# Causal convolution phase of the conv-plus-GRU kernel: half-array matmuls straight from the Toeplitz matrices instead of block-diagonal copies

A Trainium2 kernel in raw Bass, reviewed for correctness before it was run.

## The reference

~~~python
import numpy as np
import jax
import jax.numpy as jnp
def _softmax(x, axis=-1):
    return jax.nn.softmax(x, axis=axis)
def _gelu(x):
    return jax.nn.gelu(x, approximate=True)
def _silu(x):
    return jax.nn.silu(x)
def _sigmoid(x):
    return jax.nn.sigmoid(x)
def _layernorm(x, axis=-1, eps=1e-05):
    m = jnp.mean(x, axis=axis, keepdims=True)
    v = jnp.var(x, axis=axis, keepdims=True)
    return (x - m) / jnp.sqrt(v + eps)
def _scatter_add(tgt, idx, src, axis=0):
    return tgt.at[idx].add(src)
def _segment_sum(src, seg, n):
    return jax.ops.segment_sum(src, seg, n)
kernel_name = 'mk_cond_resid_d2_seqx_r4_56b5e0'
def setup_inputs(seed: int=0):
    np.random.seed(seed)
    _w = jnp.asarray
    def _rec_inputs():
        import jax
        import jax.numpy as jnp
        _rk = jax.random.key(seed)
        x = -0.000125 + 0.9999 * jax.random.normal(jax.random.fold_in(_rk, 1), (128, 64, 512), jnp.float32)
        _lenS = 64 - jax.random.randint(jax.random.fold_in(_rk, 7), (128,), 0, max(1, 64 // 4) + 1, jnp.int32)
        _lenS2 = 64 - jax.random.randint(jax.random.fold_in(_rk, 8), (128,), 0, max(1, 64 // 4) + 1, jnp.int32)
        cond_2048 = 0.000782532 + 0.100527 * jax.random.normal(jax.random.fold_in(_rk, 11), (128, 512), jnp.float32)
        return (x, cond_2048)
    x, cond_2048 = _rec_inputs()
    def _L0_cond_setup():
        import jax, jax.numpy as jnp
        import numpy as np
        key = jax.random.key(seed)
        k1, k2, k3 = jax.random.split(key, 3)
        B, L, D, K = (4, 1024, 512, 4)
        x = jax.random.normal(k1, (B, L, D), dtype=jnp.float32)
        w = jax.random.normal(k2, (K, 1, D), dtype=jnp.float32) * 0.1
        b = jax.random.normal(k3, (D,), dtype=jnp.float32) * 0.1
        return {'x': x, 'w': w, 'b': b}
    _L0_cond_all = _L0_cond_setup()
    _L0_cond_in = {k: v for k, v in _L0_cond_all.items() if k in ('b',)}
    del _L0_cond_all
    def _L1_cond_setup():
        import jax, jax.numpy as jnp
        import numpy as np
        B, T, D = (16, 128, 512)
        key = jax.random.key(seed)
        k0, k1, k2, k3 = jax.random.split(key, 4)
        scale = 1.0 / np.sqrt(D)
        return {'initial_state': jax.random.normal(k0, (B, D), jnp.float32), 'inputs': jax.random.normal(k1, (B, T, D), jnp.float32), 'W_ih': jax.random.normal(k2, (D, 3 * D), jnp.float32) * scale, 'W_hh': jax.random.normal(k3, (D, 3 * D), jnp.float32) * scale, 'b_ih': jnp.zeros((3 * D,), jnp.float32), 'b_hh': jnp.zeros((3 * D,), jnp.float32)}
    _L1_cond_all = _L1_cond_setup()
    _L1_cond_in = {k: v for k, v in _L1_cond_all.items() if k in ('W_ih', 'W_hh', 'b_ih', 'b_hh')}
    del _L1_cond_all
    return {'x': x, 'cond_2048': cond_2048, 'L0_cond_b': _L0_cond_in['b'], 'L1_cond_W_ih': _L1_cond_in['W_ih'], 'L1_cond_W_hh': _L1_cond_in['W_hh'], 'L1_cond_b_ih': _L1_cond_in['b_ih'], 'L1_cond_b_hh': _L1_cond_in['b_hh']}
def reference(x, cond_2048, L0_cond_b, L1_cond_W_ih, L1_cond_W_hh, L1_cond_b_ih, L1_cond_b_hh):
    import jax
    import jax.numpy as jnp
    def _L0_cond_ref(x, w, b):
        import jax, jax.numpy as jnp
        import numpy as np
        K = w.shape[0]
        D = x.shape[-1]
        y = jax.lax.conv_general_dilated(x, w, window_strides=(1,), padding=[(K - 1, 0)], feature_group_count=D, dimension_numbers=('NWC', 'WIO', 'NWC'))
        return y + b
    def _L1_cond_ref(initial_state, inputs, W_ih, W_hh, b_ih, b_hh):
        import jax, jax.numpy as jnp
        import numpy as np
        B, T, D = (16, 128, 512)
        def cell(h, x):
            gi = x @ W_ih + b_ih
            gh = h @ W_hh + b_hh
            i_r, i_z, i_n = jnp.split(gi, 3, axis=-1)
            h_r, h_z, h_n = jnp.split(gh, 3, axis=-1)
            r = jax.nn.sigmoid(i_r + h_r)
            z = jax.nn.sigmoid(i_z + h_z)
            n = jnp.tanh(i_n + r * h_n)
            h_new = (1.0 - z) * n + z * h
            return (h_new, h_new)
        xs = jnp.swapaxes(inputs, 0, 1)
        _, hs = jax.lax.scan(cell, initial_state, xs)
        return jnp.swapaxes(hs, 0, 1)
    x = x + _L0_cond_ref(x, cond_2048[:, None, :], L0_cond_b)
    x = x + _L1_cond_ref(cond_2048, x, L1_cond_W_ih, L1_cond_W_hh, L1_cond_b_ih, L1_cond_b_hh)
    return x
_drawn_inputs = setup_inputs
def setup_inputs(seed=0):
    import zlib
    import numpy as np
    out = dict(_drawn_inputs(seed))
    spreads = {'L1_cond_b_ih': (0.0, 0.1), 'L1_cond_b_hh': (0.0, 0.272)}
    factors = {}
    for name, (base, spread) in spreads.items():
        noise = np.random.default_rng([zlib.crc32(name.encode()), seed]).standard_normal(out[name].shape)
        drawn = base * np.exp(spread * noise) if base else spread * noise
        out[name] = jnp.asarray(drawn.astype(out[name].dtype))
    for name, factor in factors.items():
        out[name] = (out[name] * factor).astype(out[name].dtype)
    return out
~~~

## The kernel before

This version passed the check below.

~~~python
from contextlib import ExitStack
import concourse.bass as bass
from concourse import mybir
P = 128
F32 = mybir.dt.float32
F32R = mybir.dt.float32r
ALU = mybir.AluOpType
ACT = mybir.ActivationFunctionType
KW = 4
RING = 4
SLICE = 32
PIECE = 8
BANK = 512
def conv_residual_gru(
    nc: bass.Bass,
    x: bass.AP,
    taps: bass.AP,
    conv_b: bass.AP,
    w_ih: bass.AP,
    w_hh: bass.AP,
    b_ih: bass.AP,
    b_hh: bass.AP,
    out: bass.AP,
):
    B, T, D = x.shape
    K = taps.shape[0]
    NG = w_ih.shape[1]
    assert B == P and 2 * T == P and NG == 3 * D and D == 4 * P == BANK and K >= T and taps.shape[1] == D
    KB = D // P
    CH = D // (2 * P)
    GROUPS = P // SLICE
    PIECES = SLICE // PIECE
    NPIECE = CH * GROUPS * PIECES
    QUAD = 32
    QUADS = P // QUAD
    BPAIRS = BANK // P
    NBANK = CH * P // BPAIRS
    PBANKS = PIECE // BPAIRS
    STRIPS = P // SLICE
    def x_strip(k, q):
        c, g = k // 2, k % 2 * 2 + q // 2
        return c * 2 * P + q % 2 * P + g * SLICE
    R, Z, N = 0, D, 2 * D
    GROUP_BANKS = NBANK // (CH * GROUPS)
    GCOLS = T * 2 * SLICE
    xres = nc.dram_tensor("xres", [2, KB, B, T, 2 * SLICE], F32, kind="Internal").ap()
    top = [2048]
    def place(name, cols, dtype=F32, parts=P):
        t = nc.alloc_sbuf_tensor_at(name, [parts, cols], dtype, offset=top[0])
        top[0] += cols * KW
        return t
    x0_at = top[0]
    x_sb = [place(f"x_sb{c}", B * P) for c in range(CH)]
    x1_at = x0_at + B * P * KW
    toep1_at = top[0]
    top[0] += T * P * KW
    diag_at = top[0]
    diag = [place(f"diag{n}", PIECE * P) for n in range(2)]
    conv_bias = place("conv_bias", D)
    ident = place("ident", P + T)
    window_at = top[0]
    window = place("window", P + T, F32R)
    in_matrix = place("in_matrix", T)
    taps_at = top[0]
    taps_hi, taps_lo = (place(n, CH * P, F32R) for n in ("taps_hi", "taps_lo"))
    toep0_at = top[0]
    top[0] = toep1_at
    toep_span = place("toep_span", (toep0_at - toep1_at) // KW + T * P)
    to_toep0 = (toep0_at - toep1_at) // KW
    toep = [toep_span[:, to_toep0:to_toep0 + T * P], toep_span[:, 0:T * P]]
    stage_at = top[0]
    stages = [place("stage0", GCOLS)]
    assert top[0] <= nc.SBUF_PARTITION_SIZE_BYTES - 64
    QUARTER = B // 4
    assert QUARTER * P == GCOLS
    top[0] = x1_at + 3 * GCOLS * KW
    stages.append(place("stage1", GCOLS))
    assert top[0] == toep1_at
    top[0] = toep0_at
    stages.append(place("stage2", GCOLS))
    assert T * P // 2 == GCOLS and GROUPS == 4
    top[0] = x0_at
    kept = place("kept", GROUPS * GCOLS)
    top[0] = x0_at + (GROUPS - 1) * GCOLS * KW
    stages.append(place("stage3", GCOLS))
    assert top[0] <= x1_at
    top[0] = stage_at
    taps_sb = place("taps_sb", CH * P)
    taps_plus = place("taps_plus", CH * P)
    lag0_row = place("lag0_row", 1)
    top[0] = taps_at
    h = place("h", D)
    assert top[0] <= toep0_at
    top[0] = window_at
    x0_stored = place("x0_stored", D // 2)
    assert top[0] <= taps_at
    top[0] = toep0_at
    raw = [place(f"w_{name}_raw", KB * NG) for name in ("ih", "hh")]
    assert top[0] <= stage_at + GCOLS * KW
    top[0] = x1_at
    hi, lo = [], []
    for name in ("ih", "hh"):
        hi.append(place(f"w_{name}_hi", KB * NG, F32R))
        lo.append(place(f"w_{name}_lo", KB * NG, F32R))
    assert top[0] <= diag_at
    top[0] = diag_at
    hT_hi, hT_lo, xT_hi, xT_lo = (place(n, D, F32R) for n in ("hT_hi", "hT_lo", "xT_hi", "xT_lo"))
    x0_kept = place("x0_kept", D // 2)
    assert top[0] <= diag_at + (2 * PIECE * P + D) * KW
    top[0] = toep0_at
    bias_ih, bias_hh, bias_rz = place("bias_ih", NG), place("bias_hh", NG), place("bias_rz", N)
    xT = place("xT", D)
    x_quads1, x_quads2, xt0 = place("x_quads1", D), place("x_quads2", D), place("xt0", D)
    assert top[0] <= toep0_at + KB * NG * KW
    out_t0, out_t1 = place("out_t0", D), place("out_t1", D)
    pre_r, pre_z, r, z, n_gate = (place(n, D) for n in ("pre_r", "pre_z", "r", "z", "n_gate"))
    new_h, new_x, reset_h, pre_n = (place(n, D) for n in ("new_h", "new_x", "reset_h", "pre_n"))
    h_less_n = place("h_less_n", D)
    assert top[0] <= stage_at + GCOLS * KW
    top[0] = x0_at
    xt1, xt2, xt3 = (place(f"xt{n}", D) for n in (1, 2, 3))
    x_quads0, x_quads3 = place("x_quads0", D), place("x_quads3", D)
    out_t2, out_t3 = place("out_t2", D), place("out_t3", D)
    assert top[0] <= x0_at + GCOLS * KW
    xt = [xt0, xt1, xt2, xt3]
    x_quads = [x_quads0, x_quads1, x_quads2, x_quads3]
    out_t = [out_t0, out_t1, out_t2, out_t3]
    def stage(g):
        if g >= GROUPS:
            return kept[:, (g - GROUPS) * GCOLS:(g - GROUPS + 1) * GCOLS]
        return stages[g][:, :]
    ctx = ExitStack()
    with ctx:
        bank = [ctx.enter_context(nc.psum_tensor(f"bank{n}", [P, BANK], F32)) for n in range(8)]
        ps_r, ps_z, ps_in, ps_hn, _, ps_hT = bank[:6]
        ps_x0 = (bank[4], ps_hn)
        def sem(name):
            return ctx.enter_context(nc.semaphore(name))
        taps_loaded = sem("taps_loaded")
        lag0_row_set = sem("lag0_row_set")
        taps_plus_ready = sem("taps_plus_ready")
        taps_hi_ready = sem("taps_hi_ready")
        taps_lo_ready = sem("taps_lo_ready")
        window_ready = sem("window_ready")
        in_matrix_set = sem("in_matrix_set")
        x_loaded = [sem(f"x_loaded{c}") for c in range(CH)]
        shift_done = sem("shift_done")
        toep_even_ready = sem("toep_even_ready")
        toep_odd_ready = sem("toep_odd_ready")
        bias_loaded = sem("bias_loaded")
        diag_zeroed = sem("diag_zeroed")
        ident_set = sem("ident_set")
        diag_ready = sem("diag_ready")
        conv_done = sem("conv_done")
        stage_ready = sem("stage_ready")
        xres_stored = [sem(f"xres_stored{g}") for g in range(CH * GROUPS)]
        group0_stored = [sem(f"group0_stored{n}") for n in range(2)]
        group1_stored = [sem(f"group1_stored{n}") for n in range(2)]
        early_stored = sem("early_stored")
        raw_loaded = [sem(f"raw_loaded_{name}") for name in ("ih", "hh")]
        w_hi_ready = sem("w_hi_ready")
        w_lo_ready = sem("w_lo_ready")
        w_lo_pool_ready = sem("w_lo_pool_ready")
        h0_loaded = sem("h0_loaded")
        x0_stored_loaded = sem("x0_stored_loaded")
        x0_kept_ready = sem("x0_kept_ready")
        bias_ih_loaded = sem("bias_ih_loaded")
        bias_hh_loaded = sem("bias_hh_loaded")
        bias_rz_ready = sem("bias_rz_ready")
        xt_loaded = [sem(f"xt_loaded{n}") for n in range(RING)]
        x_quads_loaded = [sem(f"x_quads_loaded{n}") for n in range(RING)]
        xT0_done = sem("xT0_done")
        xT0_hi_ready = sem("xT0_hi_ready")
        xT0_lo_ready = sem("xT0_lo_ready")
        xT_ready = sem("xT_ready")
        xT_hi_ready = sem("xT_hi_ready")
        xT_lo_ready = sem("xT_lo_ready")
        hT_done = sem("hT_done")
        hT_hi_ready = sem("hT_hi_ready")
        hT_lo_ready = sem("hT_lo_ready")
        gi_done = sem("gi_done")
        gh_r_done = sem("gh_r_done")
        gh_n_done = sem("gh_n_done")
        gh_z_done = sem("gh_z_done")
        new_x_ready = sem("new_x_ready")
        pre_r_ready = sem("pre_r_ready")
        r_ready = sem("r_ready")
        new_h_ready = sem("new_h_ready")
        reset_h_ready = sem("reset_h_ready")
        pre_n_ready = sem("pre_n_ready")
        n_ready = sem("n_ready")
        h_less_n_ready = sem("h_less_n_ready")
        pre_z_ready = sem("pre_z_ready")
        z_ready = sem("z_ready")
        z_part_ready = sem("z_part_ready")
        h_ready = sem("h_ready")
        out_ready = sem("out_ready")
        out_stored = [sem(f"out_stored{n}") for n in range(RING)]
        ROUNDS = T // RING
        assert T % RING == 0 and ROUNDS >= 3
        def rounds(eng, peel_first, body):
            if peel_first:
                for u in range(RING):
                    body(0, u)
            with eng.Fori(1 if peel_first else 0, ROUNDS - 1) as i:
                for u in range(RING):
                    body(i, u)
            for u in range(RING):
                body(ROUNDS - 1, u)
        def first(i, u):
            return not isinstance(i, bass.RuntimeValue) and i == 0 and u == 0
        def last(i, u):
            return not isinstance(i, bass.RuntimeValue) and i == ROUNDS - 1 and u == RING - 1
        def split_order(which):
            parts = [(k, g) for k in range(KB) for g in (R, Z, N)] if which == 0 else \
                    [(k, g) for g in (R, N, Z) for k in range(KB)]
            return [(k, g, slice(k * NG + g, k * NG + g + D)) for k, g in parts]
        def on_pool(which, k, g):
            return (k > 0 and g == N) if which == 0 else (k >= 2 and g == Z)
        def number(which, k, g):
            parts = [(w, kk, gg) for w in range(which + 1) for kk, gg, _ in split_order(w)]
            parts = parts[:parts.index((which, k, g)) + 1]
            return sum(on_pool(*part) == on_pool(which, k, g) for part in parts)
        LOW_DVE, LOW_POOL = number(1, 1, Z), number(1, KB - 1, Z)
        def low_weights(eng, which, cols):
            return eng.tensor_tensor(lo[which][:, cols], raw[which][:, cols],
                                     hi[which][:, cols].bitcast(F32), ALU.subtract)
        block = ctx.enter_context(nc.Block())
        def to_toeplitz(copy, u):
            first = toep_span[:, u * PIECE:(u + 1) * PIECE]
            both = bass.AP(first.tensor, first.offset,
                           [first.ap[0], [to_toep0, CH], [T * PIECE, P // PIECE], [1, PIECE]])
            return copy(both, bank[u % 8][:, 0:CH * P].rearrange("p (c n i) -> p c n i", c=CH, i=PIECE),
                        in_matrix[:, u:u + 1])
        def load_taps(eng, half):
            for_both = taps[K - T:K, :].rearrange("s (c h i) -> s h c i", c=CH, h=2)[:, half]
            eng.dma_start(taps_sb[half * T:(half + 1) * T, :].rearrange("s (c i) -> s c i", c=CH),
                          for_both).then_inc(taps_loaded, 16)
        def store_times(eng, g, u0, u1, done):
            columns = slice(u0 * 2 * SLICE, u1 * 2 * SLICE)
            eng.dma_start(xres[g % 2, g // 2, :, u0:u1, :].rearrange("b u e -> b (u e)"),
                         stage(g)[:, columns]).then_inc(done, 16)
        late_groups = range(GROUPS, CH * GROUPS)
        @block.sync
        def _(sp):
            def load_x(c, b0, b1):
                for half in range(2):
                    ch = (2 * c + half) * P
                    sp.dma_start(
                        x_sb[c][half * T:(half + 1) * T, b0 * P:b1 * P].rearrange("s (b i) -> s b i", i=P),
                        x[b0:b1, :, ch:ch + P].rearrange("b s i -> s b i"),
                    ).then_inc(x_loaded[c], 16)
            def store_group(g):
                sp.wait_ge(stage_ready, (g + 1) * GROUP_BANKS)
                sp.dma_start(xres[g % 2, g // 2].rearrange("b u e -> b (u e)"), stage(g)).then_inc(xres_stored[g], 16)
            load_taps(sp, 0)
            load_x(0, 0, B)
            load_x(1, 0, 3 * QUARTER)
            sp.wait_ge(stage_ready, GROUP_BANKS)
            store_times(sp, 0, 0, T // 2, group0_stored[0])
            sp.wait_ge(stage_ready, 2 * GROUP_BANKS)
            for n in range(2):
                store_times(sp, 1, n * T // 2, (n + 1) * T // 2, group1_stored[n])
            for n in range(2):
                sp.wait_ge(group1_stored[n], 16)
                load_x(1, 3 * QUARTER + n * QUARTER // 2, 3 * QUARTER + (n + 1) * QUARTER // 2)
            store_group(2)
            store_times(sp, 0, T // 2, T, group0_stored[1])
            store_group(3)
            sp.wait_ge(diag_ready, NPIECE // CH)
            sp.wait_ge(xres_stored[2], 16)
            def load_weights(which, w):
                for k in range(KB):
                    for q in range(STRIPS):
                        row = k * P + q * SLICE if which else x_strip(k, q)
                        sp.dma_start(raw[which][q * SLICE:(q + 1) * SLICE, k * NG:(k + 1) * NG],
                                     w[row:row + SLICE, :]).then_inc(raw_loaded[which], 16)
            load_weights(0, w_ih)
            def load_xt(u, back):
                for g in range(2):
                    sp.dma_start(
                        xt[u][:, :].rearrange("b (k g e) -> b g k e", k=KB, g=2)[:, g],
                        xres[g, :, :, bass.ds(back, 1), :].rearrange("k b o e -> b k (o e)"),
                    ).then_inc(xt_loaded[u], 16)
            def load_x_quads(u, back):
                for q in range(QUADS):
                    g, e = q // 2, q % 2 * SLICE
                    sp.dma_start(
                        x_quads[u][q * QUAD:(q + 1) * QUAD, :].rearrange("p (w a) -> p w a", a=SLICE),
                        xres[g, :, :, bass.ds(back, 1), e:e + SLICE].rearrange("k (Q p) o a -> p (k Q) (o a)", Q=QUADS),
                    ).then_inc(x_quads_loaded[u], 16)
            sp.dma_start(h[:, :], taps).then_inc(h0_loaded, 16)
            sp.wait_ge(xres_stored[3], 16)
            for n in range(2):
                sp.wait_ge(group0_stored[n], 16)
            for g in range(2):
                sp.dma_start(x0_stored[:, :].rearrange("b (k g e) -> b g k e", g=2, e=2 * SLICE)[:, g],
                             xres[g, 0:KB // CH, :, T - 1, :].rearrange("k b e -> b k e")).then_inc(x0_stored_loaded, 16)
            load_weights(1, w_hh)
            sp.wait_ge(w_lo_ready, number(0, KB - 1, Z))
            sp.wait_ge(w_lo_pool_ready, number(0, KB - 1, N))
            sp.dma_start(bias_ih[:, :], b_ih.partition_broadcast(P)).then_inc(bias_ih_loaded, 16)
            sp.wait_ge(early_stored, 16 * len(late_groups))
            load_x_quads(1, T - 2)
            sp.dma_start(bias_hh[:, :], b_hh.partition_broadcast(P)).then_inc(bias_hh_loaded, 16)
            load_xt(0, T - 1)
            load_x_quads(2, T - 3)
            for g in late_groups[:2]:
                store_times(sp, g, 0, T - RING, xres_stored[g])
            sp.wait_ge(xres_stored[GROUPS], 16)
            sp.wait_ge(x0_kept_ready, 1)
            load_x_quads(3, T - 4)
            for t in (1, 2, 3):
                load_xt(t, T - 1 - t)
            for g in late_groups[2:]:
                store_times(sp, g, 0, T - RING, xres_stored[g])
            for g in late_groups[1:]:
                sp.wait_ge(xres_stored[g], 16)
            def step(i, u):
                sp.wait_ge(out_ready, i * RING + u + 1)
                t = i * RING + u
                sp.dma_start(out[:, bass.ds(t, 1), :].rearrange("b o d -> b (o d)"),
                             out_t[u][:, :]).then_inc(out_stored[u], 16)
                if isinstance(i, bass.RuntimeValue) or i < ROUNDS - 1:
                    load_xt(u, T - 1 - RING - u - i * RING)
                    load_x_quads(u, T - 1 - RING - u - i * RING)
            rounds(sp, False, step)
            for u in range(RING):
                sp.wait_ge(out_stored[u], 16 * ROUNDS)
        @block.gpsimd
        def _(pool):
            def ones_where(out, base, pattern):
                return nc.gpsimd.affine_select(out=out, in_=out, compare_op=ALU.not_equal, fill=1.0, base=base,
                                               pattern=pattern, channel_multiplier=1)
            nc.gpsimd.memset(lag0_row[:, :], 0.0).then_inc(lag0_row_set, 1)
            for n in range(2):
                pool.wait_ge(lag0_row_set, n + 1)
                ones_where(lag0_row[:, :], 1 - (n + 1) * T, [[0, 1]]).then_inc(lag0_row_set, 1)
            nc.gpsimd.memset(ident[:, :], 0.0).then_inc(ident_set, 1)
            pool.wait_ge(ident_set, 1)
            ones_where(ident[:, :], 0, [[-1, P + T]]).then_inc(ident_set, 1)
            nc.gpsimd.memset(in_matrix[:, :], 1.0).then_inc(in_matrix_set, 1)
            pool.wait_ge(in_matrix_set, 1)
            nc.gpsimd.affine_select(out=in_matrix[0:T, :], in_=in_matrix[0:T, :], compare_op=ALU.is_ge, fill=0.0,
                                    base=T - 1, pattern=[[-1, T]], channel_multiplier=-1).then_inc(in_matrix_set, 1)
            pool.wait_ge(in_matrix_set, 2)
            for n in range(2):
                nc.gpsimd.memset(diag[n][:, :], 0.0).then_inc(diag_zeroed, 1)
            for which in range(2):
                for n, (k, g, cols) in enumerate(split_order(which)):
                    if on_pool(which, k, g):
                        pool.wait_ge(w_hi_ready, which * KB * 3 + n + 1)
                        low_weights(nc.gpsimd, which, cols).then_inc(w_lo_pool_ready, 1)
            pool.wait_ge(bias_ih_loaded, 16)
            pool.wait_ge(bias_hh_loaded, 16)
            pool.wait_ge(w_lo_pool_ready, LOW_POOL)
            pool.wait_ge(w_lo_ready, number(0, KB - 1, Z))
            for g in (R, Z):
                nc.gpsimd.tensor_tensor(bias_rz[:, g:g + D], bias_ih[:, g:g + D], bias_hh[:, g:g + D],
                                        ALU.add).then_inc(bias_rz_ready, 1)
        @block.scalar
        def _(act):
            load_taps(act, 1)
            act.dma_start(conv_bias[:, :], conv_b.partition_broadcast(P)).then_inc(bias_loaded, 16)
            act.wait_ge(ident_set, 2)
            nc.scalar.activation(window[:, :], ident[:, :], ACT.Copy).then_inc(window_ready, 1)
            act.wait_ge(taps_plus_ready, CH)
            nc.scalar.activation(taps_hi[:, :], taps_plus[:, :], ACT.Copy).then_inc(taps_hi_ready, 1)
            act.wait_ge(in_matrix_set, 2)
            for u in range(0, T, 2):
                act.wait_ge(shift_done, u + 1)
                to_toeplitz(lambda o, i, m: nc.scalar.activation(o, i, ACT.Identity, scale=m),
                            u).then_inc(toep_even_ready, 1)
            act.wait_ge(diag_zeroed, 2)
            for p in range(NPIECE):
                c, i0 = p // (NPIECE // CH), p % (NPIECE // CH) * PIECE
                if p == 0:
                    act.wait_ge(toep_even_ready, T // 2)
                    act.wait_ge(toep_odd_ready, T // 2)
                if p >= 2:
                    act.wait_ge(conv_done, (p - 1) * PBANKS)
                for half in range(2):
                    rows = slice(half * T, (half + 1) * T)
                    m = nc.scalar.activation(
                        diag[p % 2][rows, :].rearrange("s (i h u) -> s i h u", i=PIECE, h=2)[:, :, half, :],
                        toep[c][rows, i0 * T:(i0 + PIECE) * T].rearrange("s (u i) -> s i u", u=T), ACT.Copy)
                m.then_inc(diag_ready, 1)
            def x0_hi(half):
                cols = slice(half * D // 2, (half + 1) * D // 2)
                act.wait_ge(xT0_done, half + 1)
                nc.scalar.activation(xT_hi[:, cols], ps_x0[half][:, 0:D // 2], ACT.Copy).then_inc(xT0_hi_ready, 1)
            act.wait_ge(conv_done, NBANK)
            x0_hi(0)
            for which in range(2):
                act.wait_ge(raw_loaded[which], 16 * KB * STRIPS)
                for n, (k, g, cols) in enumerate(split_order(which)):
                    nc.scalar.activation(hi[which][:, cols], raw[which][:, cols], ACT.Copy).then_inc(w_hi_ready, 1)
                    if which == 0 and n == 2:
                        act.wait_ge(stage_ready, NBANK)
                        for late in late_groups:
                            store_times(act, late, T - RING, T, early_stored)
                    if which == 0 and n == 4:
                        x0_hi(1)
                    if which == 0 and n == 6:
                        act.wait_ge(hT_done, 1)
                        nc.scalar.activation(hT_hi[:, :], ps_hT[:, :], ACT.Copy).then_inc(hT_hi_ready, 1)
            def step(i, u):
                t = i * RING + u
                if not last(i, u):
                    act.wait_ge(gi_done, t + 1)
                    act.wait_ge(xT_ready, t + 1)
                    nc.scalar.activation(xT_hi[:, :], xT[:, :], ACT.Copy).then_inc(xT_hi_ready, 1)
                act.wait_ge(pre_r_ready, t + 1)
                nc.scalar.activation(r[:, :], pre_r[:, :], ACT.Sigmoid).then_inc(r_ready, 1)
                act.wait_ge(pre_n_ready, t + 1)
                nc.scalar.activation(n_gate[:, :], pre_n[:, :], ACT.Tanh).then_inc(n_ready, 1)
                act.wait_ge(pre_z_ready, t + 1)
                nc.scalar.activation(z[:, :], pre_z[:, :], ACT.Sigmoid).then_inc(z_ready, 1)
                if not last(i, u):
                    act.wait_ge(hT_done, t + 2)
                    nc.scalar.activation(hT_hi[:, :], ps_hT[:, :], ACT.Copy).then_inc(hT_hi_ready, 1)
            rounds(act, False, step)
        @block.vector
        def _(dve):
            dve.wait_ge(taps_loaded, 16 * 2)
            dve.wait_ge(lag0_row_set, 3)
            for c in range(CH):
                nc.vector.tensor_scalar(taps_plus[:, (1 - c) * P:(2 - c) * P], taps_sb[:, c * P:(c + 1) * P],
                                        lag0_row[:, 0:1], None, ALU.add).then_inc(taps_plus_ready, 1)
            dve.wait_ge(taps_hi_ready, 1)
            nc.vector.tensor_tensor(taps_lo[:, :], taps_plus[:, :], taps_hi[:, :].bitcast(F32),
                                    ALU.subtract).then_inc(taps_lo_ready, 1)
            dve.wait_ge(in_matrix_set, 2)
            for u in range(1, T, 2):
                dve.wait_ge(shift_done, u + 1)
                to_toeplitz(lambda o, i, m: nc.vector.tensor_scalar(o, i, m, None, ALU.mult),
                            u).then_inc(toep_odd_ready, 1)
            dve.wait_ge(bias_loaded, 16)
            def low_part(lo_out, full, hi_in, hi_ready, lo_ready, count):
                dve.wait_ge(hi_ready, count)
                nc.vector.tensor_tensor(lo_out[:, :], full[:, :], hi_in[:, :].bitcast(F32),
                                        ALU.subtract).then_inc(lo_ready, 1)
            for m in range(NBANK):
                g, i0 = m // GROUP_BANKS, m % GROUP_BANKS * BPAIRS
                c = g // GROUPS
                dve.wait_ge(conv_done, m + 1)
                if i0 == 0 and g == GROUPS - 1:
                    dve.wait_ge(conv_done, (g + 1) * GROUP_BANKS)
                if i0 == 0 and g == CH * GROUPS - 1:
                    dve.wait_ge(xres_stored[GROUPS - 1], 16)
                i1 = (g % GROUPS) * SLICE + i0
                bias = conv_bias[:, c * 2 * P:(c + 1) * 2 * P].rearrange("b (h i) -> b i h", h=2)
                nc.vector.tensor_tensor(
                    stage(g).rearrange("b (u h i) -> b i h u", h=2, i=SLICE)[:, i0:i0 + BPAIRS],
                    bank[m % 8][:, :].rearrange("b (i h u) -> b i h u", i=BPAIRS, h=2),
                    bias[:, i1:i1 + BPAIRS, :].unsqueeze(3).to_broadcast([P, BPAIRS, 2, T]),
                    ALU.add,
                ).then_inc(stage_ready, 1)
            dve.wait_ge(stage_ready, NBANK)
            nc.vector.tensor_copy(
                x0_kept[:, :].rearrange("b (g e) -> b g e", g=GROUPS),
                kept[:, :].rearrange("b (g u e) -> b g u e", g=GROUPS, u=T)[:, :, T - 1, :],
            ).then_inc(x0_kept_ready, 1)
            def x0_lo(half):
                cols = slice(half * D // 2, (half + 1) * D // 2)
                dve.wait_ge(xT0_hi_ready, half + 1)
                nc.vector.tensor_tensor(xT_lo[:, cols], ps_x0[half][:, 0:D // 2], xT_hi[:, cols].bitcast(F32),
                                        ALU.subtract).then_inc(xT0_lo_ready, 1)
            x0_lo(0)
            for which in range(2):
                for n, (k, g, cols) in enumerate(split_order(which)):
                    if not on_pool(which, k, g):
                        dve.wait_ge(w_hi_ready, which * KB * 3 + n + 1)
                        low_weights(nc.vector, which, cols).then_inc(w_lo_ready, 1)
                    if which == 0 and n == 4:
                        x0_lo(1)
                    if which == 0 and n == 8:
                        low_part(hT_lo, ps_hT, hT_hi, hT_hi_ready, hT_lo_ready, 1)
            def step(i, u):
                t = i * RING + u
                if not last(i, u):
                    nxt = (u + 1) % RING
                    dve.wait_ge(x_quads_loaded[nxt], 16 * QUADS * (i + 1))
                    if not first(i, u):
                        dve.wait_ge(xT_lo_ready, t)
                    nc.vector.transpose(xT[:, :], x_quads[nxt][:, :]).then_inc(xT_ready, 1)
                if first(i, u):
                    dve.wait_ge(bias_ih_loaded, 16)
                    dve.wait_ge(w_lo_pool_ready, LOW_POOL)
                dve.wait_ge(gi_done, t + 1)
                nc.vector.tensor_tensor(new_x[:, :], ps_in[:, :], bias_ih[:, N:NG], ALU.add).then_inc(new_x_ready, 1)
                if not last(i, u):
                    low_part(xT_lo, xT, xT_hi, xT_hi_ready, xT_lo_ready, t + 1)
                if first(i, u):
                    dve.wait_ge(bias_rz_ready, 1)
                dve.wait_ge(gh_r_done, t + 1)
                nc.vector.tensor_tensor(pre_r[:, :], ps_r[:, :], bias_rz[:, R:R + D], ALU.add).then_inc(pre_r_ready, 1)
                dve.wait_ge(gh_n_done, t + 1)
                nc.vector.tensor_tensor(new_h[:, :], ps_hn[:, :], bias_hh[:, N:NG], ALU.add).then_inc(new_h_ready, 1)
                dve.wait_ge(new_h_ready, t + 1)
                dve.wait_ge(r_ready, t + 1)
                nc.vector.tensor_tensor(reset_h[:, :], new_h[:, :], r[:, :], ALU.mult).then_inc(reset_h_ready, 1)
                dve.wait_ge(reset_h_ready, t + 1)
                nc.vector.tensor_tensor(pre_n[:, :], reset_h[:, :], new_x[:, :], ALU.add).then_inc(pre_n_ready, 1)
                if first(i, u):
                    dve.wait_ge(bias_rz_ready, 2)
                dve.wait_ge(gh_z_done, t + 1)
                nc.vector.tensor_tensor(pre_z[:, :], ps_z[:, :], bias_rz[:, Z:Z + D], ALU.add).then_inc(pre_z_ready, 1)
                dve.wait_ge(n_ready, t + 1)
                nc.vector.tensor_tensor(h_less_n[:, :], h[:, :], n_gate[:, :],
                                        ALU.subtract).then_inc(h_less_n_ready, 1)
                dve.wait_ge(h_less_n_ready, t + 1)
                dve.wait_ge(z_ready, t + 1)
                nc.vector.tensor_tensor(h_less_n[:, :], z[:, :], h_less_n[:, :], ALU.mult).then_inc(z_part_ready, 1)
                dve.wait_ge(z_part_ready, t + 1)
                nc.vector.tensor_tensor(h[:, :], n_gate[:, :], h_less_n[:, :], ALU.add).then_inc(h_ready, 1)
                dve.wait_ge(h_ready, t + 1)
                dve.wait_ge(xt_loaded[u], 32 * (i + 1))
                if isinstance(i, bass.RuntimeValue) or i > 0:
                    dve.wait_ge(out_stored[u], 16 * i)
                for c in range(CH):
                    m = nc.vector.tensor_tensor(
                        out_t[u][:, c * 2 * P:(c + 1) * 2 * P].rearrange("b (h g i) -> b h g i", h=2, g=GROUPS),
                        xt[u][:, c * 2 * P:(c + 1) * 2 * P].rearrange("b (g h i) -> b h g i", h=2, g=GROUPS),
                        h[:, c * 2 * P:(c + 1) * 2 * P].rearrange("b (h g i) -> b h g i", h=2, g=GROUPS),
                        ALU.add)
                m.then_inc(out_ready, 1)
                if not last(i, u):
                    low_part(hT_lo, ps_hT, hT_hi, hT_hi_ready, hT_lo_ready, t + 2)
            dve.wait_ge(h0_loaded, 16)
            dve.wait_ge(w_lo_ready, LOW_DVE)
            rounds(dve, True, step)
        @block.tensor
        def _(pe):
            pe.wait_ge(window_ready, 1)
            pe.wait_ge(taps_lo_ready, 1)
            for u in range(T):
                if u >= 8:
                    pe.wait_ge(toep_odd_ready if u % 2 else toep_even_ready, (u - 8) // 2 + 1)
                for part in (taps_hi, taps_lo):
                    mm = nc.tensor.matmul(bank[u % 8][:, 0:CH * P], window[:, u:u + P], part[:, :],
                                          start=part is taps_hi, stop=part is taps_lo)
                mm.then_inc(shift_done, 1)
            pe.wait_ge(toep_even_ready, T // 2)
            pe.wait_ge(toep_odd_ready, T // 2)
            for p in range(NPIECE):
                c, i0 = p // (NPIECE // CH), p % (NPIECE // CH) * PIECE
                if i0 == 0:
                    pe.wait_ge(x_loaded[c], 16 * 2 * (3 if c else 1))
                pe.wait_ge(diag_ready, p + 1)
                for j in range(PIECE):
                    m = (p * PIECE + j) // BPAIRS
                    if j % BPAIRS == 0 and m >= 8:
                        pe.wait_ge(stage_ready, m - 7)
                    mm = nc.tensor.matmul(
                        bank[m % 8][:, j % BPAIRS * P:(j % BPAIRS + 1) * P],
                        x_sb[c][:, :].rearrange("s (b i) -> s i b", b=B)[:, i0 + j, :],
                        diag[p % 2][:, j * P:(j + 1) * P], start=True, stop=True)
                    if j % BPAIRS == BPAIRS - 1:
                        mm.then_inc(conv_done, 1)
            def transpose(psum, done, block_of):
                for k in range(KB):
                    mm = nc.tensor.transpose(psum[:, k * P:(k + 1) * P], block_of(k), ident[:, 0:P])
                mm.then_inc(done, 1)
            def h_block(k):
                return h[:, k * P:(k + 1) * P]
            def block_product(psum, part_hi, part_lo, which, gate, k, start, stop):
                rows = slice(k * P, (k + 1) * P)
                cols = slice(k * NG + gate, k * NG + gate + D)
                for n, (a, w) in enumerate(((part_hi, hi), (part_hi, lo), (part_lo, hi))):
                    mm = nc.tensor.matmul(psum[:, :], a[:, rows], w[which][:, cols],
                                          start=start and n == 0, stop=stop and n == 2)
                return mm
            def product(psum, part_hi, part_lo, which, gate, start, stop):
                for k in range(KB):
                    mm = block_product(psum, part_hi, part_lo, which, gate, k,
                                       start and k == 0, stop and k == KB - 1)
                return mm
            def x_product(psum, gate, stop):
                return product(psum, xT_hi, xT_lo, 0, gate, True, stop)
            def h_product(psum, gate, start):
                return product(psum, hT_hi, hT_lo, 1, gate, start, True)
            def low_weights_ready(which, k, gate):
                pe.wait_ge(w_lo_pool_ready if on_pool(which, k, gate) else w_lo_ready, number(which, k, gate))
            def transpose_x0(half, x0):
                for k in range(KB // 2):
                    mm = nc.tensor.transpose(ps_x0[half][:, k * P:(k + 1) * P], x0[:, k * P:(k + 1) * P], ident[:, 0:P])
                mm.then_inc(xT0_done, 1)
            pe.wait_ge(ident_set, 2)
            pe.wait_ge(x0_stored_loaded, 32)
            pe.wait_ge(stage_ready, NBANK - 3)
            transpose_x0(0, x0_stored)
            pe.wait_ge(h0_loaded, 16)
            pe.wait_ge(stage_ready, NBANK - 2)
            transpose(ps_hT, hT_done, h_block)
            pe.wait_ge(stage_ready, NBANK)
            pe.wait_ge(x0_kept_ready, 1)
            transpose_x0(1, x0_kept)
            for k in range(KB):
                pe.wait_ge(xT0_lo_ready, k // 2 + 1)
                for psum, gate, stop in ((ps_r, R, False), (ps_z, Z, False), (ps_in, N, True)):
                    low_weights_ready(0, k, gate)
                    mm = block_product(psum, xT_hi, xT_lo, 0, gate, k, k == 0, stop and k == KB - 1)
            mm.then_inc(gi_done, 1)
            def weights_ready(i, u, gate):
                if first(i, u):
                    for k in range(KB):
                        low_weights_ready(1, k, gate)
            def step(i, u):
                t = i * RING + u
                pe.wait_ge(hT_lo_ready, t + 1)
                weights_ready(i, u, R)
                h_product(ps_r, R, False).then_inc(gh_r_done, 1)
                weights_ready(i, u, N)
                h_product(ps_hn, N, True).then_inc(gh_n_done, 1)
                weights_ready(i, u, Z)
                h_product(ps_z, Z, False).then_inc(gh_z_done, 1)
                if not last(i, u):
                    pe.wait_ge(xT_lo_ready, t + 1)
                    pe.wait_ge(pre_r_ready, t + 1)
                    x_product(ps_r, R, False)
                    pe.wait_ge(new_x_ready, t + 1)
                    x_product(ps_in, N, True)
                    pe.wait_ge(h_ready, t + 1)
                    transpose(ps_hT, hT_done, h_block)
                    pe.wait_ge(pre_z_ready, t + 1)
                    x_product(ps_z, Z, False).then_inc(gi_done, 1)
            rounds(pe, True, step)
_INS = ["x", "cond_2048", "L0_cond_b", "L1_cond_W_ih", "L1_cond_W_hh", "L1_cond_b_ih", "L1_cond_b_hh"]
_OUTS = [((128, 64, 512), "float32")]
def kernel(**inputs):
    import numpy as _np
    import concourse.bacc as _bacc
    from concourse import mybir as _mybir
    from concourse.bass_utils import run_bass_kernel_spmd as _run
    nc = _bacc.Bacc("TRN2", target_bir_lowering=False, num_devices=1, dynamic_dma_scratch_size=1024)
    arrays, args = {}, []
    for name in _INS:
        a = _np.ascontiguousarray(inputs[name])
        arrays[f"in_{name}_dram"] = a
        args.append(nc.dram_tensor(f"in_{name}_dram", a.shape, _mybir.dt.from_np(a.dtype), kind="ExternalInput").ap())
    for i, (shape, dtype) in enumerate(_OUTS):
        dt = _mybir.dt.from_np(_np.dtype(dtype))
        args.append(nc.dram_tensor(f"out_{i}_dram", shape, dt, kind="ExternalOutput").ap())
    conv_residual_gru(nc, *args)
    r = _run(nc, [arrays], core_ids=[0])
    return r.results[0]["out_0_dram"]
~~~

## The change

The convolution used to copy Toeplitz pieces on ScalarE into zeroed block-diagonal buffers, so that one full-height matmul served a pair of channels. This version stores each Toeplitz matrix with the output times contiguous per channel. TensorE multiplies each channel's 64 rows directly, the lower and upper row halves going to an even and an odd PSUM bank. This removes the diagonal buffers, their memsets, the ScalarE copies and two semaphores, and VectorE evacuates eight channels of one half per bank.

~~~diff
--- before.py
+++ after.py
@@ -54,9 +54,9 @@
     x1_at = x0_at + B * P * KW
     toep1_at = top[0]
     top[0] += T * P * KW
     diag_at = top[0]
-    diag = [place(f"diag{n}", PIECE * P) for n in range(2)]
+    top[0] += 2 * PIECE * P * KW
     conv_bias = place("conv_bias", D)
     ident = place("ident", P + T)
     window_at = top[0]
     window = place("window", P + T, F32R)
@@ -147,11 +147,9 @@
         shift_done = sem("shift_done")
         toep_even_ready = sem("toep_even_ready")
         toep_odd_ready = sem("toep_odd_ready")
         bias_loaded = sem("bias_loaded")
-        diag_zeroed = sem("diag_zeroed")
         ident_set = sem("ident_set")
-        diag_ready = sem("diag_ready")
         conv_done = sem("conv_done")
         stage_ready = sem("stage_ready")
         xres_stored = [sem(f"xres_stored{g}") for g in range(CH * GROUPS)]
         group0_stored = [sem(f"group0_stored{n}") for n in range(2)]
@@ -226,12 +224,11 @@
             return eng.tensor_tensor(lo[which][:, cols], raw[which][:, cols],
                                      hi[which][:, cols].bitcast(F32), ALU.subtract)
         block = ctx.enter_context(nc.Block())
         def to_toeplitz(copy, u):
-            first = toep_span[:, u * PIECE:(u + 1) * PIECE]
-            both = bass.AP(first.tensor, first.offset,
-                           [first.ap[0], [to_toep0, CH], [T * PIECE, P // PIECE], [1, PIECE]])
-            return copy(both, bank[u % 8][:, 0:CH * P].rearrange("p (c n i) -> p c n i", c=CH, i=PIECE),
+            first = toep_span[:, u:u + 1]
+            both = bass.AP(first.tensor, first.offset, [first.ap[0], [to_toep0, CH], [T, P]])
+            return copy(both, bank[u % 8][:, 0:CH * P].rearrange("p (c i) -> p c i", c=CH),
                         in_matrix[:, u:u + 1])
         def load_taps(eng, half):
             for_both = taps[K - T:K, :].rearrange("s (c h i) -> s h c i", c=CH, h=2)[:, half]
             eng.dma_start(taps_sb[half * T:(half + 1) * T, :].rearrange("s (c i) -> s c i", c=CH),
@@ -266,9 +263,9 @@
                 load_x(1, 3 * QUARTER + n * QUARTER // 2, 3 * QUARTER + (n + 1) * QUARTER // 2)
             store_group(2)
             store_times(sp, 0, T // 2, T, group0_stored[1])
             store_group(3)
-            sp.wait_ge(diag_ready, NPIECE // CH)
+            sp.wait_ge(conv_done, NBANK // CH)
             sp.wait_ge(xres_stored[2], 16)
             def load_weights(which, w):
                 for k in range(KB):
                     for q in range(STRIPS):
@@ -343,10 +340,8 @@
             pool.wait_ge(in_matrix_set, 1)
             nc.gpsimd.affine_select(out=in_matrix[0:T, :], in_=in_matrix[0:T, :], compare_op=ALU.is_ge, fill=0.0,
                                     base=T - 1, pattern=[[-1, T]], channel_multiplier=-1).then_inc(in_matrix_set, 1)
             pool.wait_ge(in_matrix_set, 2)
-            for n in range(2):
-                nc.gpsimd.memset(diag[n][:, :], 0.0).then_inc(diag_zeroed, 1)
             for which in range(2):
                 for n, (k, g, cols) in enumerate(split_order(which)):
                     if on_pool(which, k, g):
                         pool.wait_ge(w_hi_ready, which * KB * 3 + n + 1)
@@ -370,22 +365,8 @@
             for u in range(0, T, 2):
                 act.wait_ge(shift_done, u + 1)
                 to_toeplitz(lambda o, i, m: nc.scalar.activation(o, i, ACT.Identity, scale=m),
                             u).then_inc(toep_even_ready, 1)
-            act.wait_ge(diag_zeroed, 2)
-            for p in range(NPIECE):
-                c, i0 = p // (NPIECE // CH), p % (NPIECE // CH) * PIECE
-                if p == 0:
-                    act.wait_ge(toep_even_ready, T // 2)
-                    act.wait_ge(toep_odd_ready, T // 2)
-                if p >= 2:
-                    act.wait_ge(conv_done, (p - 1) * PBANKS)
-                for half in range(2):
-                    rows = slice(half * T, (half + 1) * T)
-                    m = nc.scalar.activation(
-                        diag[p % 2][rows, :].rearrange("s (i h u) -> s i h u", i=PIECE, h=2)[:, :, half, :],
-                        toep[c][rows, i0 * T:(i0 + PIECE) * T].rearrange("s (u i) -> s i u", u=T), ACT.Copy)
-                m.then_inc(diag_ready, 1)
             def x0_hi(half):
                 cols = slice(half * D // 2, (half + 1) * D // 2)
                 act.wait_ge(xT0_done, half + 1)
                 nc.scalar.activation(xT_hi[:, cols], ps_x0[half][:, 0:D // 2], ACT.Copy).then_inc(xT0_hi_ready, 1)
@@ -442,19 +423,20 @@
                                         ALU.subtract).then_inc(lo_ready, 1)
             for m in range(NBANK):
                 g, i0 = m // GROUP_BANKS, m % GROUP_BANKS * BPAIRS
                 c = g // GROUPS
-                dve.wait_ge(conv_done, m + 1)
+                half, i0 = m % 2, i0 // (2 * BPAIRS) * 2 * BPAIRS
+                dve.wait_ge(conv_done, m // 2 * 2 + 2)
                 if i0 == 0 and g == GROUPS - 1:
                     dve.wait_ge(conv_done, (g + 1) * GROUP_BANKS)
                 if i0 == 0 and g == CH * GROUPS - 1:
                     dve.wait_ge(xres_stored[GROUPS - 1], 16)
                 i1 = (g % GROUPS) * SLICE + i0
                 bias = conv_bias[:, c * 2 * P:(c + 1) * 2 * P].rearrange("b (h i) -> b i h", h=2)
                 nc.vector.tensor_tensor(
-                    stage(g).rearrange("b (u h i) -> b i h u", h=2, i=SLICE)[:, i0:i0 + BPAIRS],
-                    bank[m % 8][:, :].rearrange("b (i h u) -> b i h u", i=BPAIRS, h=2),
-                    bias[:, i1:i1 + BPAIRS, :].unsqueeze(3).to_broadcast([P, BPAIRS, 2, T]),
+                    stage(g).rearrange("b (u h i) -> b i h u", h=2, i=SLICE)[:, i0:i0 + 2 * BPAIRS, half, :],
+                    bank[m % 8][:, :].rearrange("b (i u) -> b i u", i=2 * BPAIRS),
+                    bias[:, i1:i1 + 2 * BPAIRS, half].unsqueeze(2).to_broadcast([P, 2 * BPAIRS, T]),
                     ALU.add,
                 ).then_inc(stage_ready, 1)
             dve.wait_ge(stage_ready, NBANK)
             nc.vector.tensor_copy(
@@ -542,23 +524,22 @@
                                           start=part is taps_hi, stop=part is taps_lo)
                 mm.then_inc(shift_done, 1)
             pe.wait_ge(toep_even_ready, T // 2)
             pe.wait_ge(toep_odd_ready, T // 2)
-            for p in range(NPIECE):
-                c, i0 = p // (NPIECE // CH), p % (NPIECE // CH) * PIECE
+            for m in range(0, NBANK, 2):
+                c, i0 = m // (NBANK // CH), m % (NBANK // CH) * BPAIRS
                 if i0 == 0:
                     pe.wait_ge(x_loaded[c], 16 * 2 * (3 if c else 1))
-                pe.wait_ge(diag_ready, p + 1)
-                for j in range(PIECE):
-                    m = (p * PIECE + j) // BPAIRS
-                    if j % BPAIRS == 0 and m >= 8:
-                        pe.wait_ge(stage_ready, m - 7)
-                    mm = nc.tensor.matmul(
-                        bank[m % 8][:, j % BPAIRS * P:(j % BPAIRS + 1) * P],
-                        x_sb[c][:, :].rearrange("s (b i) -> s i b", b=B)[:, i0 + j, :],
-                        diag[p % 2][:, j * P:(j + 1) * P], start=True, stop=True)
-                    if j % BPAIRS == BPAIRS - 1:
-                        mm.then_inc(conv_done, 1)
+                if m >= 8:
+                    pe.wait_ge(stage_ready, m - 6)
+                for j in range(2 * BPAIRS):
+                    for half in range(2):
+                        rows = slice(half * T, (half + 1) * T)
+                        mm = nc.tensor.matmul(
+                            bank[(m + half) % 8][:, j * T:(j + 1) * T],
+                            x_sb[c][rows, :].rearrange("s (b i) -> s i b", b=B)[:, i0 + j, :],
+                            toep[c][rows, (i0 + j) * T:(i0 + j + 1) * T], start=True, stop=True)
+                mm.then_inc(conv_done, 2)
             def transpose(psum, done, block_of):
                 for k in range(KB):
                     mm = nc.tensor.transpose(psum[:, k * P:(k + 1) * P], block_of(k), ident[:, 0:P])
                 mm.then_inc(done, 1)
~~~

## The check

The check is the build for the chip, then a run in the instruction-level simulator with its race detector on. The run must end, and the outputs must be finite and agree with the reference within bounds. The ways it can end:

A. it passes
B. a data race: two accesses to the same memory (SBUF, PSUM or DRAM) that nothing orders, a PSUM bank conflict among them
C. a semaphore race: a wait that different increments can meet, or an increment or clear that is not ordered with a wait and can change what the wait sees
D. deadlock or hang: instructions wait on each other for ever, whether the build finds the cycle, the simulator stops, or the run times out
E. NaN or inf turns up in an output or on the way
F. wrong values: finite, but they differ from the reference by more than the check allows
G. a read of memory that was never written or still holds another tile's data, or an access out of bounds
H. the build refuses the kernel: no space, an operand or instruction that the hardware rules do not allow, or a check of the builder such as low-precision accumulation
I. the chip stops the program with an error

## The review, before the run

**Toeplitz layout.** The write pattern `[[to_toep0, CH], [T, P]]` from column `u` puts channel i, time u at `i*T + u`. The matmul reads `toep[c][rows, (i0 + j) * T:(i0 + j + 1) * T]`, so the two agree. `to_toep0` is 8192+2048+512+192+192+64+512 = 11712. The largest column written is 63+11712+127·64 = 19903, inside the 19904-column span. All u, i, both c and all partitions are written. ScalarE and VectorE now interleave single words (even and odd u), but no word is shared.

**PE to VectorE.** For even m, PE fills banks m%8 and (m+1)%8 and adds 2 to `conv_done`. VectorE waits for `m // 2 * 2 + 2`, which covers both banks. Every wait on `conv_done` (pairs, 32, 64) is an even value, and only PE increments it, in order.

**Bank reuse.** Banks for m and m+1 last held m-8 and m-7. `pe.wait_ge(stage_ready, m - 6)` means both were evacuated. The first eight banks are freed by the two toep waits of T//2.

**Deadlock.** VectorE waits for `conv_done` 32 before stage 3, with 24 banks staged. PE's m=30 needs exactly `stage_ready` 24, so it completes. SP's new wait for 32 follows `store_group(3)`, which already implies it. At m=32 PE needs `x_loaded[1]` 96 = 3 loads × 2 halves × 16.

**Row tiles.** Half 0 uses partitions 0–63 and half 1 uses 64–127. The Trainium skill's PSUM page says different row tiles must not write one bank and quadrant at once. Here half 0 always has even banks and half 1 odd ones. The TensorE page says matmuls finish in program order, so one increment on the last matmul covers both halves.

**Overlaid SBUF now read by PE.**
- Stage 2 covers toep0 columns 0–4095, which are channels 0–63, read for m=0–15. VectorE first writes it at m=16, after `conv_done` 18. Later c=0 reads start at column 4096.
- Raw weights cover toep0. SP waits for `sp.wait_ge(conv_done, NBANK // CH)`, all c=0 matmuls, and for `xres_stored[2]`.
- High and low weights cover x1 and toep1. ScalarE keeps `act.wait_ge(conv_done, NBANK)`, and VectorE and Pool follow through `w_hi_ready`.
- `h` over the taps and `x0_stored` over `window` and `in_matrix` come after `conv_done` 32. PE had by then waited for both toep semaphores, so the ScalarE and VectorE reads are ordered too.
- Stage 3 and `kept` over x0 keep their `conv_done` 32 and `xres_stored[3]` waits.
- The old diagonal space stays reserved for `hT_hi` through `xT_lo`, which are written in full before use. Nothing relied on its zeros.

**Evacuation indices.** PE's `m % 32 * 4` gives channels 0, 8, … 120. VectorE's rounded i0 plus `(g % GROUPS) * SLICE` gives the same for both members of a pair. The bank view (8, 64) matches `j*T`. The stage slice `[:, i0:i0+8, half, :]` and the bias `[:, i1:i1+8, half]` are both [128, 8, 64] and select channel c·256 + half·128 + i.

**After the convolution.** Bank 4 is last used by m=60, freed at `stage_ready` 61. Bank 5 is freed at 62 and bank 3 by 64. The transpose waits still fit.

**Numerics and PSUM bits.** The fp32 products are the same, without the zero terms. Each matmul is its own start/stop group on its own columns, as before, so clearing the written bits loses no sum.

**Least trusted place.** The new matmul form deserves the least trust: fp32 operands based at partition 64 with no explicit tile position, and `mm.then_inc(conv_done, 2)`. The skill's overview describes compute semaphores as stepping by 1, so a builder check might object. The TensorE page allows start partition 64 and takes the tile position from the operands. Nothing shown refuses an increment of 2.

A 83%, B 4%, C 1%, D 1%, E 1%, F 3%, G 1%, H 5%, I 1%.

Forecast: A

## The result

The version passed the check. It also gave the right result on a Trainium2 chip.

## An earlier try

An earlier version of this change read memory that it had not written, or went out of bounds:

~~~text
RuntimeError: Attempt to read data for sbuf tensor toep_span_57 (id: 14) accessed memory that's potentially conflicting with
  - stage2_60 (line 49, 
~~~

From that version to this one:

~~~diff
--- before.py
+++ after.py
@@ -225,10 +225,9 @@
                                      hi[which][:, cols].bitcast(F32), ALU.subtract)
         block = ctx.enter_context(nc.Block())
         def to_toeplitz(copy, u):
-            first = toep_span[:, u * PIECE:(u + 1) * PIECE]
-            both = bass.AP(first.tensor, first.offset,
-                           [first.ap[0], [to_toep0, CH], [T * PIECE, P // PIECE], [1, PIECE]])
-            return copy(both, bank[u % 8][:, 0:CH * P].rearrange("p (c n i) -> p c n i", c=CH, i=PIECE),
+            first = toep_span[:, u:u + 1]
+            both = bass.AP(first.tensor, first.offset, [first.ap[0], [to_toep0, CH], [T, P]])
+            return copy(both, bank[u % 8][:, 0:CH * P].rearrange("p (c i) -> p c i", c=CH),
                         in_matrix[:, u:u + 1])
         def load_taps(eng, half):
             for_both = taps[K - T:K, :].rearrange("s (c h i) -> s h c i", c=CH, h=2)[:, half]
@@ -538,7 +537,7 @@
                         mm = nc.tensor.matmul(
                             bank[(m + half) % 8][:, j * T:(j + 1) * T],
                             x_sb[c][rows, :].rearrange("s (b i) -> s i b", b=B)[:, i0 + j, :],
-                            toep[c][rows, :].rearrange("s (u i) -> s i u", u=T)[:, i0 + j, :], start=True, stop=True)
+                            toep[c][rows, (i0 + j) * T:(i0 + j + 1) * T], start=True, stop=True)
                 mm.then_inc(conv_done, 2)
             def transpose(psum, done, block_of):
                 for k in range(KB):
~~~

## Which parts matter

Each of these was run through the same check:

- the change without its part at lines 151 to 233 (from `diag_zeroed = sem("diag_zeroed")`) of the kernel before: gave wrong values ("output 0 (128, 64, 512): relative error 1.417e+00 (under 2e-2 is asked for); farthest at (118, 59, 335): 2.843194007873535 for -6.0720391273498535")

## Why

**Layout of the Toeplitz matrices.** The writer's `[[to_toep0, CH], [T, P]]`, starting at column u, puts time u of channel i at column i·64 + u. The matmul reads `toep[c][rows, (i0 + j) * T:(i0 + j + 1) * T]`, which is the same 64 columns in time order.

Two runs decide this place.
- **Left-out part.** With lines 151 to 233 left unchanged, the old writer puts channel n·8 + i at n·512 + u·8 + i under the new reader. Eight channels still fill the same 512 columns, so the lifetimes stay the same and only the values are permuted. That run ended with a relative error of 1.417.
- **Earlier try.** The old writer was paired with a reader viewing the matrix as `"s (u i) -> s i u"`, stride 128. One channel then spans nearly all 8192 columns. Stage 2 lies over columns 0–4095 of toep0, and the message names `toep_span_57` against `stage2_60`. By arithmetic that reader also disagreed with the writer, but the conflict came first.

**Stage 2 over toep0.** With channels contiguous, columns 0–4095 are channels 0–63, read by pairs m = 0 to 14. VectorE first writes stage 2 at m = 16, after waiting `conv_done` 18, and later matmuls of that matrix start at column 4096. So the overlay needs channels 0–63 kept within columns 0–4095, which the old eight-channel blocks also did, and the arithmetic needs the writer and the reader to agree.

**Weights over toep0.** PE is now the last reader of toep0, where ScalarE was before. SP's guard became `sp.wait_ge(conv_done, NBANK // CH)`, a value of 32, reached after every c = 0 matmul. Keeping the old `diag_ready` semaphore and SP's wait on it would hang, since nothing increments it any more (not run).

**PSUM banks.** A pair fills m%8 and (m+1)%8, last used by m-8 and m-7. `pe.wait_ge(stage_ready, m - 6)` covers both. The old m - 7 would leave the second bank open to an overwrite during its evacuation (not run). VectorE's wait of `m // 2 * 2 + 2` is reached only when the whole pair is done.

**No deadlock, with no slack.** At m = 24 VectorE waits for `conv_done` 32 before its 25th increment of `stage_ready`. PE's pair m = 30 waits for 30 - 6 = 24, which the 24 earlier evacuations have given, and then raises `conv_done` to 32. Had PE asked for 25 there, each would wait for the other (not run).

**Halves in separate banks.** Half 0 uses partitions 0–63 and writes even banks. Half 1 uses 64–127 and writes odd banks. The Trainium skill's PSUM page says writes from different row tiles to one bank and quadrant at the same time collide. Keeping the old interleave of both halves within a bank would have invited that (not run).

**Numbers.** Each matmul has `start=True, stop=True` on its own 64 columns and nothing accumulates across matmuls, so clearing a bank's written bits loses no sum. The dropped products were multiplications by the zero blocks.

**Evacuation.** PE's first channel, m % 32 · 4, equals the rounded `i0` plus the group's 32-channel offset. Stage and bias slices select the same `half`.

**What is not settled.** No run removed the `m - 6` wait, the `conv_done` wait on SP or the even and odd bank split, so their need is reasoned from the code. The left-out part also held the semaphore declarations, but the writer is the only piece of it that reaches the values.

## On a chip

The Trainium skill's PSUM page says row tiles that collide in one bank and quadrant can give an error or silently wrong sums on hardware; nothing shown says that the simulator models this. Here the code sends the two halves to different banks, and the run on a Trainium2 chip gave the right result, which does not by itself show that every timing is safe.

## The review in hindsight

The forecast was right. The deciding step was to match writer and reader by formula, "puts channel i, time u at `i*T + u`", and then to map stage 2 to "toep0 columns 0–4095, which are channels 0–63". The earlier try failed at that same overlay, and the run with the writer left out failed on that same agreement. The tight count at m = 30, `stage_ready` exactly 24, was also worked out.

Its 5% for a build refusal rested on an increment of 2 and on operands starting at partition 64. The pass shows that both are accepted.

A small gap is that stage 0 over `taps_plus` and stage 1 over the last quarter of x1 were not worked through. Both overlays stand as before. PE's waits for both Toeplitz semaphores put the reads of the taps before the first evacuation.

## What to carry to other kernels

When a copy stage is removed and the matmul reads the source directly, write out the writer's and the reader's index formulas and compare them: a mismatch of layout can leave every lifetime intact and show only as wrong values. Also work out which columns each read spans while other buffers overlay that memory, because a strided view can keep the whole buffer live where a contiguous one frees it piece by piece. Move every guard that named the old reader to the new one, and recount bank waits when work is grouped in pairs.
